# A change to a kernel

A Trainium2 kernel in Tile for eight cores. Each change is traced through the code before it is run; then its result is given, and at the end why.

## The inputs

From the reference program:

~~~python
kernel_name = 'mk_hybrid_d1_jaxref_r8_c45269'
~~~

The reference program's inputs, by name, type and shape, before any split over the cores:

~~~text
L0_attn_a_x: bfloat16 [4, 512, 128]
L0_attn_a_W: bfloat16 [400, 128]
L0_attn_b_Wi: bfloat16 [128, 128]
L0_attn_b_Wf: bfloat16 [128, 128]
L0_attn_b_Wg: bfloat16 [128, 128]
L0_attn_b_conv_i: bfloat16 [128, 4]
L0_attn_b_conv_f: bfloat16 [128, 4]
L0_attn_b_g_norm_weight: bfloat16 [128]
L0_attn_b_Wo: bfloat16 [128, 128]
L0_ffn_gate_w: bfloat16 [8, 128]
L0_ffn_expert_bias: bfloat16 [8]
L0_ffn_w1: bfloat16 [8, 128, 352]
L0_ffn_w2: bfloat16 [8, 352, 128]
L0_ffn_w3: bfloat16 [8, 128, 352]
~~~

## The kernel

This version passes the check below.

~~~python
import numpy as np
import ml_dtypes
from contextlib import ExitStack
import concourse.bass as bass
import concourse.tile as tile
from concourse import mybir
BF, F16, F32 = mybir.dt.bfloat16, mybir.dt.float16, mybir.dt.float32
U32, I32 = mybir.dt.uint32, mybir.dt.int32
A = mybir.AluOpType
AF = mybir.ActivationFunctionType
AX = mybir.AxisListType
PSUM = bass.MemoryType.PSUM
GROUP = [list(range(8))]
EPS = 1e-7
LN_EPS = 1e-5
MAX_F = float(np.exp(72.0))
MAX_RS = 4.0
MIN_NORM, MAX_NORM = 1e-5, 1e37
def input_shard_spec():
    return {"L0_attn_a_x": (("core_a", "core_b"), None, None)}
def _consts():
    i = np.arange(128)
    u, s = i[:, None], i[None, :]
    ident = np.eye(128)
    cen = np.eye(128) - 1.0 / 128
    m1 = ((u > 63) & (u <= s)).astype(float) - ((u <= 63) & (u > s)).astype(float)
    h = np.repeat((i > 63).astype(float)[:, None], 128, 1)
    return np.concatenate([ident, cen, -m1, h, np.ones((128, 128))], 1).astype(ml_dtypes.bfloat16)
def _parity():
    out = []
    for p in range(2):
        u = np.arange(128)[:, None]
        tok = 2 * np.arange(64)[None, :] + p
        pref = (u <= tok).astype(float)
        m1 = ((u > 63) & (u <= tok)).astype(float) - ((u <= 63) & (u > tok)).astype(float)
        h = np.repeat((u > 63).astype(float), 64, 1)
        one, z = np.ones((128, 64)), np.zeros((128, 64))
        out.append(np.concatenate([m1, h, z, m1, pref, one, z, pref], 1))
    return np.stack(out, 1).astype(ml_dtypes.bfloat16)
def _maskbits():
    u = np.arange(128)[:, None]
    out = np.full((128, 2, 198), 0x7FFFFFFF, np.uint32)
    low = np.full((128, 2, 2), MIN_NORM, np.float32)
    low[0, 0, 0] = 3e-8
    out[:, :, 196:198] = low.view(np.uint32)
    for p in range(2):
        tok = 2 * np.arange(64)[None, :] + p
        out[:, p, 0:64] = np.where(u <= tok, 0x7FFFFFFF, 0)
        out[:, p, 128:192] = (u == tok).astype(np.float32).view(np.uint32)
        for j in range(4):
            out[:, p, 192 + j] = ((np.arange(128) // 8) % 4 == j).astype(np.float32).view(np.uint32)
    return out
def _slow():
    u, j = np.arange(128)[:, None], np.arange(768)[None, :]
    tri = (np.arange(128)[None, :] >= u).astype(float)
    hm = (u // 8 == np.arange(16)[None, :]).astype(float)
    tab = np.concatenate([np.zeros((128, 384)), tri, np.ones((128, 384)), hm], 1).astype(ml_dtypes.bfloat16)
    msk = np.stack([np.where(j - 256 <= 2 * u + p, 0.0, -1e30) for p in range(2)]).astype(ml_dtypes.bfloat16)
    return tab, msk
def kernel(tc, ins, outs):
    nc = tc.nc
    g = {k[3:]: v for k, v in ins.items()}
    x_d, out = g["attn_a_x"], outs[0]
    V, S, G, T = nc.vector, nc.scalar, nc.gpsimd, nc.tensor
    cst_d = nc.inline_tensor(_consts(), name="cst_tab")
    par_d = nc.inline_tensor(_parity(), name="par_tab")
    mb_d = nc.inline_tensor(_maskbits(), name="mb_tab")
    slow_tab, slow_msk = _slow()
    st_d = nc.inline_tensor(slow_tab, name="slow_tab")
    sm_d = nc.inline_tensor(slow_msk, name="slow_msk")
    ET = mybir.EngineType
    with ExitStack() as ctx:
        ctx.enter_context(tc.manual_schedule(engines={ET.PE, ET.Activation, ET.DVE, ET.Pool, ET.SP}))
        cp = ctx.enter_context(tc.tile_pool(name="cp", bufs=1))
        us = ctx.enter_context(tc.tile_pool(name="us", bufs=4))
        fh = ctx.enter_context(tc.tile_pool(name="fh", bufs=3))
        ps = ctx.enter_context(tc.tile_pool(name="ps", bufs=1, space=PSUM))
        pre = [""]
        sb = lambda shape, dt, name: cp.tile(shape, dt, name=pre[0] + name)
        psS = lambda name: ps.tile([128, 512], F32, name=name, tag="S", bufs=4)
        psM = lambda name, shape=(128, 512), dt=F32: ps.tile(list(shape), dt, name=name, tag="M", bufs=1)
        psO = lambda name, shape=(128, 512), dt=F32: ps.tile(list(shape), dt, name=name, tag="O", bufs=3)
        cst = sb([128, 640], BF, "cst")
        S.dma_start(out=cst[:, 0:256], in_=cst_d[:, 0:256])
        w_n = sb([100, 4, 128], BF, "w_n")
        nc.sync.dma_start(out=w_n[:], in_=g["attn_a_W"].rearrange("(p k) c -> p k c", k=4))
        xn = sb([128, 4, 128], BF, "xn")
        nc.sync.dma_start(out=xn[:], in_=x_d[0].rearrange("(k p) c -> p k c", p=128))
        junk = sb([128, 512], BF, "junk")
        V.memset(junk[:], 0.0)
        S.preload_act_table_set("natural_log_exp_and_others")
        def warm(n, dst=None):
            if dst is None:
                dst = psS("warm")[:]
            for _ in range(n):
                T.matmul(dst, junk[:, 0:128], junk[:, 0:dst.shape[-1]], start=True, stop=True)
        warm(6)
        pid = nc.partition_id()
        par_i = pid % 2
        mb2 = sb([128, 2, 198], U32, "mb2")
        nc.sync.dma_start(out=mb2[:], in_=mb_d[:])
        nc.sync.dma_start(out=cst[:, 256:640], in_=cst_d[:, 256:640])
        par2 = sb([128, 2, 512], BF, "par2")
        nc.sync.dma_start(out=par2[:], in_=par_d[:])
        gw_n = sb([8, 128], BF, "gw_n")
        nc.sync.dma_start(out=gw_n[:], in_=g["ffn_gate_w"][:, :])
        xo = sb([128, 2, 128], BF, "xo")
        nc.sync.dma_start(out=xo[:], in_=x_d[0].rearrange("(t i q) c -> q i t c", t=2, q=2)[bass.ds(par_i, 1)].rearrange("o i t c -> (o i) t c"))
        ebias = sb([128, 8], BF, "ebias")
        nc.sync.dma_start(out=ebias[:], in_=g["ffn_expert_bias"].rearrange("(o e) -> o e", o=1).broadcast_to([128, 8]))
        w1t = sb([128, 8, 384], BF, "w1t")
        w3t = sb([128, 8, 384], BF, "w3t")
        w2t = sb([128, 8, 3, 128], BF, "w2t")
        nc.sync.dma_start(out=w1t[:, :, 0:352], in_=g["ffn_w1"].rearrange("e d f -> d e f"))
        nc.sync.dma_start(out=w3t[:, :, 0:352], in_=g["ffn_w3"].rearrange("e d f -> d e f"))
        hw = {}
        for nm in ["Wf", "Wi", "Wg", "Wo"]:
            hw[nm] = sb([128, 128], BF, "h" + nm)
            nc.sync.dma_start(out=hw[nm][:], in_=g["attn_b_" + nm][:, :])
        cb = {}
        for nm in ["conv_f", "conv_i"]:
            cb[nm] = sb([128, 128, 4], BF, "cb" + nm)
            nc.sync.dma_start(out=cb[nm][:], in_=g["attn_b_" + nm].rearrange("(o d) k -> o d k", o=1).broadcast_to([128, 128, 4]))
        gnw = sb([128, 1], BF, "gnw")
        nc.sync.dma_start(out=gnw[:], in_=g["attn_b_g_norm_weight"].rearrange("(d o) -> d o", o=1))
        for c in range(3):
            n = 128 if c < 2 else 96
            nc.sync.dma_start(out=w2t[0:n, :, c, :], in_=g["ffn_w2"][:, c * 128:c * 128 + n, :].rearrange("e f d -> f e d"))
        ident, CEN, M1N, HH, ONE = (cst[:, 128 * k:128 * k + 128] for k in range(5))
        one_col = sb([128, 1], F32, "one_col")
        eps_ln = sb([128, 1], F32, "eps_ln")
        mhalf = sb([128, 1], F32, "mhalf")
        one32 = sb([128, 128], F32, "one32")
        KTq = sb([128, 4, 512], F16, "KTq")
        G.memset(KTq[:], 0.0)
        V.memset(one_col[:], 1.0)
        V.memset(eps_ln[:], LN_EPS)
        V.memset(mhalf[:], -0.5)
        V.memset(one32[:], 1.0)
        P1 = sb([128, 16, 128], F16, "P1")
        P5 = sb([128, 16, 128], F16, "P5")
        G.memset(P1[:, :, 0:64], 0.0)
        G.memset(P5[:, :, 0:64], 0.0)
        G.memset(w1t[:, :, 352:384], 0.0)
        G.memset(w3t[:, :, 352:384], 0.0)
        G.memset(w2t[96:128, :, 2, :], 0.0)
        EO = sb([128, 2, 258], F16, "EO")
        G.memset(EO[:, :, 0:2], 0.0)
        def vabs(o, i):
            V.tensor_scalar(out=o.bitcast(U32), in0=i.bitcast(U32), scalar1=0x7FFFFFFF, scalar2=None, op0=A.bitwise_and)
        wps = psM("wps", (128, 4, 128), BF)
        for k in range(4):
            T.transpose(wps[:, k, 0:100], w_n[:, k, :], ident[0:100, 0:100])
        WT = sb([128, 400], BF, "WT")
        S.copy(out=WT[:].rearrange("c (p k) -> c k p", k=4), in_=wps[:, :, 0:100])
        xps = psO("xps", (128, 512), BF)
        for k in range(4):
            T.transpose(xps[:, k * 128:(k + 1) * 128], xn[:, k, :], ident)
        st = sb([128, 4, 6], F32, "st")
        mv = sb([128, 4, 2], F32, "mv")
        rs = sb([128, 4], F32, "rs")
        for k in range(4):
            V.bn_stats(out=st[:, k, :], in_=xn[:, k, :])
        for k in range(4):
            V.bn_aggr(out=mv[:, k, :], in_=st[:, k, :])
        xT = sb([128, 512], BF, "xT")
        V.tensor_copy(out=xT[:], in_=xps[:])
        wc = psS("wc")
        T.matmul(wc[:, 0:400], CEN, WT[:], start=True, stop=True)
        Wh = sb([128, 400], BF, "Wh")
        Wl = sb([128, 400], BF, "Wl")
        S.copy(out=Wh[:], in_=wc[:, 0:400])
        S.activation(out=rs[:], in_=mv[:, :, 1], func=AF.Ln, bias=eps_ln[:])
        S.activation(out=rs[:], in_=rs[:], func=AF.Exp, scale=-0.5)
        tab = sb([128, 198], U32, "tab")
        V.tensor_scalar(out=tab[:], in0=mb2[:, bass.ds(par_i, 1), :].rearrange("p o f -> p (o f)"), scalar1=0x7FFFFFFF,
                        scalar2=None, op0=A.bitwise_and)
        mA = tab[:, 0:128]
        own = tab[:, 128:192].bitcast(F32)
        mq = tab[:, 192:196].bitcast(F32)
        low = tab[:, 196:198].bitcast(F32)
        dgr = sb([128, 4, 64], F32, "dgr")
        V.tensor_tensor(out=dgr[:], in0=own.unsqueeze(1).broadcast_to([128, 4, 64]),
                        in1=rs[:].unsqueeze(2).broadcast_to([128, 4, 64]), op=A.mult)
        V.tensor_tensor(out=Wl[:], in0=wc[:, 0:400], in1=Wh[:], op=A.subtract)
        prs = sb([128, 512], BF, "prs")
        G.tensor_copy(out=prs[:], in_=par2[:, bass.ds(par_i, 1), :].rearrange("p o f -> p (o f)"))
        DA, DB, PA, PB = (prs[:, 128 * k:128 * k + 128] for k in range(4))
        kps, qps, rps = psS("kps"), psS("qps"), psM("rps")
        xqT = xT[:].rearrange("c (i q) -> c q i", q=2)[:, bass.ds(par_i, 1), :].rearrange("c o i -> c (o i)")
        T.matmul(qps[:, 0:256], Wh[:, 0:128], xqT, start=True, stop=False)
        T.matmul(kps[:], Wh[:, 128:256], xT[:], start=True, stop=False)
        gwT = sb([128, 8], F32, "gwT")
        gp = psO("gwp", (128, 8), BF)
        T.transpose(gp[:], gw_n[:], ident[0:8, 0:8])
        gb = sb([128, 8], BF, "gb")
        S.copy(out=gb[:], in_=gp[:])
        gc = psO("gwc", (128, 8))
        T.matmul(gc[:], CEN, gb[:], start=True, stop=True)
        S.copy(out=gwT[:], in_=gc[:])
        T.matmul(rps[:, 0:256], one32[:], dgr[:].rearrange("p a b -> p (a b)"), start=True, stop=True)
        T.matmul(qps[:, 0:256], Wl[:, 0:128], xqT, start=False, stop=True)
        T.matmul(kps[:], Wl[:, 128:256], xT[:], start=False, stop=True)
        rr = sb([128, 256], F32, "rr")
        S.copy(out=rr[:], in_=rps[:, 0:256])
        for q in (0, 1, 2, 3):
            S.copy(out=KTq[32 * q:32 * q + 32, q, :], in_=kps[32 * q:32 * q + 32, :])
        QT = sb([128, 4, 256], F16, "QT")
        Qs = sb([128, 256], F16, "Qs")
        V.tensor_tensor(out=Qs[:], in0=qps[:, 0:256], in1=rr[:], op=A.mult)
        for j in range(4):
            V.tensor_scalar(out=QT[:, j, :], in0=Qs[:], scalar1=mq[:, j:j + 1], scalar2=None, op0=A.mult)
        es = sb([128, 4], F32, "es")
        rs2 = sb([128, 4], F32, "rs2")
        rs3 = sb([128, 4], F32, "rs3")
        G.tensor_tensor(out=rs2[:], in0=rs[:], in1=rs[:], op=A.mult)
        G.tensor_tensor(out=rs3[:], in0=rs2[:], in1=rs[:], op=A.mult)
        V.reciprocal(out=es[:], in_=rs[:])
        G.tensor_scalar(out=es[:], in0=es[:], scalar1=EPS, scalar2=None, op0=A.mult)
        vg = [psO("vg%d" % i, (128, 2, 256)) for i in range(2)]
        for k in range(4):
            o = vg[k // 2][:, k % 2, 0:144]
            T.matmul(o, xT[:, k * 128:(k + 1) * 128], Wh[:, 256:400], start=True, stop=False)
            T.matmul(o, xT[:, k * 128:(k + 1) * 128], Wl[:, 256:400], start=False, stop=True)
        z = sb([128, 4, 16], F32, "z")
        az = sb([128, 4, 16], F32, "az")
        lg = sb([128, 4, 16], F32, "lg")
        lh = sb([128, 4, 16], BF, "lh")
        ll = sb([128, 4, 16], BF, "ll")
        fx = sb([128, 160], F32, "fx")
        f2 = fx[:, 0:64].rearrange("p (k h) -> p k h", k=4)
        e2 = fx[:, 64:160].rearrange("p (c h) -> p c h", c=6)
        Vf = sb([128, 4, 16, 9], F32, "Vf")
        Vh = sb([128, 4, 16, 9], BF, "Vh")
        Vl = sb([128, 4, 16, 9], BF, "Vl")
        f2r = sb([128, 4, 16], F32, "f2r")
        ok = sb([128, 64], F32, "ok")
        okn = sb([128, 2, 2, 16], F32, "okn")
        okr = sb([128, 4], F32, "okr")
        okm = sb([128, 2], BF, "okm")
        def fold(n):
            G.tensor_tensor(out=ok[:, 0:n // 2], in0=ok[:, 0:n // 2], in1=ok[:, n // 2:n], op=A.mult)
        def ok_exponents():
            G.tensor_scalar(out=ok[:], in0=fx[:, 0:64], scalar1=MAX_F, scalar2=None, op0=A.is_le)
            G.tensor_scalar(out=okr[:], in0=rs[:], scalar1=MAX_RS, scalar2=None, op0=A.is_le)
            fold(64)
            fold(32)
        def ok_norms(t, norm):
            G.tensor_scalar(out=okn[:, t, 0], in0=norm, scalar1=MAX_NORM, scalar2=None, op0=A.is_le)
            G.tensor_scalar(out=okn[:, t, 1], in0=norm, scalar1=low[:, t:t + 1], scalar2=None, op0=A.is_ge)
            for b in range(2):
                G.tensor_tensor(out=ok[:, 0:16], in0=ok[:, 0:16], in1=okn[:, t, b], op=A.mult)
        def ok_sum(o):
            fold(16)
            fold(8)
            G.tensor_tensor(out=ok[:, 0:4], in0=ok[:, 0:4], in1=okr[:], op=A.mult)
            G.tensor_tensor(out=okm[:], in0=ok[:, 0:2], in1=ok[:, 2:4], op=A.mult)
            T.matmul(o, ONE, okm[:], start=True, stop=True)
        def values():
            for i in range(2):
                V.tensor_tensor(out=z[:, 2 * i:2 * i + 2], in0=vg[i][:, :, 128:144],
                                in1=rs[:, 2 * i:2 * i + 2].unsqueeze(2).broadcast_to([128, 2, 16]), op=A.mult)
            vabs(az[:], z[:])
            S.activation(out=az[:], in_=az[:], func=AF.Exp, scale=-1.0)
            S.activation(out=az[:], in_=az[:], func=AF.Ln, bias=one_col[:])
            yield
            V.scalar_tensor_tensor(out=lh[:], in0=z[:], scalar=0.0, in1=az[:], op0=A.min, op1=A.subtract)
            V.scalar_tensor_tensor(out=lg[:], in0=z[:], scalar=0.0, in1=az[:], op0=A.min, op1=A.subtract)
            V.tensor_tensor(out=ll[:], in0=lg[:], in1=lh[:], op=A.subtract)
            yield
            fe = psM("fe")
            T.matmul(fe[:, 0:64], M1N, lh[:].rearrange("p a b -> p (a b)"), start=True, stop=False)
            T.matmul(fe[:, 0:64], M1N, ll[:].rearrange("p a b -> p (a b)"), start=False, stop=True)
            combos = [[(DA, 0), (PB, 1)], [(DB, 1)],
                      [(HH, 0), (ONE, 1), (PA, 2), (PB, 3)], [(HH, 1), (PA, 2), (PB, 3)], [(DA, 2), (PB, 3)], [(DB, 3)]]
            for ci, cl in enumerate(combos):
                mm = [(m, l[:, k, :]) for (m, k) in cl for l in (lh, ll)]
                for n_, (m, r) in enumerate(mm):
                    T.matmul(fe[:, 64 + 16 * ci:80 + 16 * ci], m, r, start=(n_ == 0), stop=(n_ == len(mm) - 1))
            S.activation(out=fx[:], in_=fe[:, 0:160], func=AF.Exp)
            yield
            V.tensor_tensor(out=f2r[:], in0=f2, in1=rs3[:].unsqueeze(2).broadcast_to([128, 4, 16]), op=A.mult)
            G.tensor_tensor(out=Vf[:, :, :, 8], in0=f2, in1=rs2[:].unsqueeze(2).broadcast_to([128, 4, 16]), op=A.mult)
            for i in range(2):
                for k in (2 * i, 2 * i + 1):
                    V.tensor_tensor(out=Vf[:, k, :, 0:8], in0=vg[i][:, k % 2, 0:128].rearrange("p (h d) -> p h d", d=8),
                                    in1=f2r[:, k, :].unsqueeze(2).broadcast_to([128, 16, 8]), op=A.mult)
                V.tensor_copy(out=Vh[:, 2 * i:2 * i + 2], in_=Vf[:, 2 * i:2 * i + 2])
                G.tensor_tensor(out=Vl[:, 2 * i:2 * i + 2], in0=Vf[:, 2 * i:2 * i + 2], in1=Vh[:, 2 * i:2 * i + 2], op=A.subtract)
            ok_exponents()
            yield
        Pt = [sb([128, 16, 128], F16, "P0"), P1] + [sb([128, 16, 128], F16, "P%d" % i) for i in (2, 3, 4)] + [P5]
        CB = [(0, 0, 128, True), (1, 64, 128, True), (0, 128, 256, False), (1, 128, 256, False),
              (2, 128, 256, True), (3, 192, 256, True)]
        O = {}
        ORDER = [(0, 0), (0, 1), (2, 0), (1, None), (2, 1), (3, 0), (3, 1), (4, 0), (4, 1), (5, None)]
        sc_t = {}
        def scores_pe(ci, h2):
            kb, c0, c1, masked = CB[ci]
            res = []
            for b in range(2):
                s_ = psS("s")
                qs = (2 * b, 2 * b + 1) if h2 is None else (2 * h2 + b,)
                n = 4 * (c1 - c0)
                for i, q in enumerate(qs):
                    T.matmul(s_[:, i * n:(i + 1) * n], KTq[:, q, kb * 128:(kb + 1) * 128], QT[:, :, c0:c1], start=True, stop=True)
                res.append(s_)
            return res
        us_t = {}
        def scores_abs(g_, b, eng="V"):
            kb, c0, c1, masked = CB[ORDER[g_][0]]
            n = c1 - c0
            nh = 512 // n
            if g_ not in us_t:
                us_t[g_] = us.tile([128, 1024], F32, name="u")
            ub, src = us_t[g_][:, 512 * b:512 * b + 512], sc_t[g_][b]
            if eng == "A":
                S.activation(out=ub, in_=src[:], func=AF.Abs)
            elif masked:
                m = mA[:, 0:n].unsqueeze(1).broadcast_to([128, nh, n])
                V.tensor_tensor(out=ub.rearrange("p (j n) -> p j n", n=n).bitcast(U32),
                                in0=src[:].rearrange("p (j n) -> p j n", n=n).bitcast(U32), in1=m, op=A.bitwise_and)
            else:
                vabs(ub, src[:])
        def scores_sq(g_, half=None):
            ci, h2 = ORDER[g_]
            kb, c0, c1, masked = CB[ci]
            n = c1 - c0
            h0, nh = (0, 16) if h2 is None else (8 * h2, 8)
            u = us_t[g_][:]
            if half is not None:
                nh //= 2
                h0 += half * nh
                u = u[:, 512 * half:512 * half + 512]
            S.activation(out=Pt[ci][:, h0:h0 + nh, 128 - n:128], in_=u.rearrange("p (h n) -> p h n", n=n),
                         func=AF.Square, bias=es[:, kb:kb + 1])
        def pv(g_, half=None):
            ci, h2 = ORDER[g_]
            kb = CB[ci][0]
            hs = list(range(16) if h2 is None else range(8 * h2, 8 * h2 + 8))
            if half is not None:
                hs = hs[half * len(hs) // 2:(half + 1) * len(hs) // 2]
            for h in hs:
                o = O[ci // 2][:, ci % 2, h * 9:h * 9 + 9]
                T.matmul(o, Pt[ci][:, h, :], Vh[:, kb, h, :], start=True, stop=False)
                T.matmul(o, Pt[ci][:, h, :], Vl[:, kb, h, :], start=False, stop=True)
        x1 = [sb([128, 128], F32, "x1_%d" % t) for t in range(2)]
        def combine(t):
            ow = []
            for i in ([0] if t == 0 else [1, 2]):
                o_ = sb([128, 2, 16, 9], F32, "Os%d" % i)
                V.tensor_tensor(out=o_[:].rearrange("p a h d -> p (a h) d"), in0=O[i][:].rearrange("p a (h d) -> p (a h) d", d=9),
                                in1=e2[:, 2 * i:2 * i + 2, :].rearrange("p a h -> p (a h)").unsqueeze(2).broadcast_to([128, 32, 9]), op=A.mult)
                V.tensor_tensor(out=o_[:, 0], in0=o_[:, 0], in1=o_[:, 1], op=A.add)
                ow.append(o_)
                yield
            o_ = ow[0]
            if t == 1:
                V.tensor_tensor(out=o_[:, 0], in0=o_[:, 0], in1=ow[1][:, 0], op=A.add)
            rn = sb([128, 16], F32, "rn%d" % t)
            y = sb([128, 16, 8], F32, "y%d" % t)
            V.reciprocal(out=rn[:], in_=o_[:, 0, :, 8])
            V.tensor_tensor(out=y[:], in0=o_[:, 0, :, 0:8], in1=rn[:].unsqueeze(2).broadcast_to([128, 16, 8]), op=A.mult)
            V.tensor_tensor(out=x1[t][:], in0=y[:].rearrange("p h d -> p (h d)"), in1=xo[:, t, :], op=A.add)
            ok_norms(t, o_[:, 0, :, 8])
            yield
        def slow_attention():
            tb = sb([128, 912], BF, "tb")
            mk = sb([128, 768], BF, "mk")
            nc.sync.dma_start(out=tb[:], in_=st_d[:])
            nc.sync.dma_start(out=mk[:], in_=sm_d[bass.ds(par_i, 1)].rearrange("o p f -> (o p) f"))
            tri = sb([128, 912], F32, "tri")
            V.tensor_copy(out=tri[:], in_=tb[:])
            xh = sb([128, 4, 128], F32, "xh")
            pt = psS("xhT")
            for k in range(4):
                V.tensor_scalar(out=xh[:, k, :], in0=xn[:, k, :], scalar1=mv[:, k, 0:1], scalar2=rs[:, k:k + 1], op0=A.subtract, op1=A.mult)
                T.transpose(pt[:, 128 * k:128 * k + 128], xh[:, k, :], id32[:])
            xhT = sb([128, 512], F32, "xhT")
            V.tensor_copy(out=xhT[:], in_=pt[:])
            W32 = sb([128, 400], F32, "W32")
            V.tensor_copy(out=W32[:], in_=WT[:])
            Q32, K32, V32 = sb([128, 256], F32, "Q32"), sb([128, 512], F32, "K32"), sb([128, 4, 128], F32, "V32")
            pq, pk, pv_ = psS("pq"), psS("pk"), psS("pv")
            T.matmul(pq[:, 0:256], W32[:, 0:128], xhT[:].rearrange("c (i q) -> c q i", q=2)[:, bass.ds(par_i, 1), :].rearrange("c o i -> c (o i)"),
                     start=True, stop=True)
            V.tensor_copy(out=Q32[:], in_=pq[:, 0:256])
            T.matmul(pk[:], W32[:, 128:256], xhT[:], start=True, stop=True)
            V.tensor_copy(out=K32[:], in_=pk[:])
            for k in range(4):
                T.matmul(pv_[:, 128 * k:128 * k + 128], xhT[:, 128 * k:128 * k + 128], W32[:, 256:384], start=True, stop=True)
            V.tensor_copy(out=V32[:].rearrange("p k c -> p (k c)"), in_=pv_[:])
            eps = sb([128, 1], F32, "eps")
            V.memset(eps[:], EPS)
            col = lambda nm: fh.tile([128, 1], F32, name="slow" + nm, bufs=2)
            for h in range(16):
                gl = us.tile([128, 4, 128], F32, name="gl", bufs=2)
                V.tensor_scalar(out=gl[:], in0=lg[:, :, h].unsqueeze(2).broadcast_to([128, 4, 128]), scalar1=-1.0, scalar2=None, op0=A.mult)
                pg = psO("pg")
                for k in range(4):
                    T.matmul(pg[:], gl[:, k, :], tri[:, 384 - 128 * k:896 - 128 * k], start=(k == 0), stop=(k == 3))
                for t in range(2):
                    nk = 256 * (t + 1)
                    qm = fh.tile([128, 128], F32, name="qm", bufs=2)
                    V.tensor_scalar(out=qm[:], in0=Q32[:, 128 * t:128 * t + 128], scalar1=tri[:, 896 + h:897 + h], scalar2=None, op0=A.mult)
                    ps_ = psS("slowS")
                    T.matmul(ps_[:, 0:nk], qm[:], K32[:, 0:nk], start=True, stop=True)
                    zt = us.tile([128, 512], F32, name="zt", bufs=2)
                    zz = zt[:, 0:nk]
                    vabs(zz, ps_[:, 0:nk])
                    S.activation(out=zz, in_=zz, func=AF.Ln, bias=eps[:])
                    V.scalar_tensor_tensor(out=zz, in0=zz, scalar=2.0, in1=pg[:, 0:nk], op0=A.mult, op1=A.add)
                    V.tensor_tensor(out=zz, in0=zz, in1=mk[:, 256 - 256 * t:512], op=A.add)
                    mx, sm = col("mx"), col("sm")
                    V.tensor_reduce(out=mx[:], in_=zz, axis=AX.X, op=A.max)
                    V.tensor_scalar(out=mx[:], in0=mx[:], scalar1=-1.0, scalar2=None, op0=A.mult)
                    S.activation(out=zz, in_=zz, func=AF.Exp, bias=mx[:])
                    V.tensor_reduce(out=sm[:], in_=zz, axis=AX.X, op=A.add)
                    V.reciprocal(out=sm[:], in_=sm[:])
                    pT = psS("slowT")
                    for k in range(nk // 128):
                        T.transpose(pT[:, 128 * k:128 * k + 128], zt[:, 128 * k:128 * k + 128], id32[:])
                    zT = us.tile([128, 512], F32, name="zT", bufs=2)
                    V.tensor_copy(out=zT[:, 0:nk], in_=pT[:, 0:nk])
                    po = psM("slowO", (128, 8))
                    for k in range(nk // 128):
                        T.matmul(po[:], zT[:, 128 * k:128 * k + 128], V32[:, k, 8 * h:8 * h + 8], start=(k == 0), stop=(k == nk // 128 - 1))
                    V.scalar_tensor_tensor(out=x1[t][:, 8 * h:8 * h + 8], in0=po[:], scalar=sm[:], in1=xo[:, t, 8 * h:8 * h + 8], op0=A.mult, op1=A.add)
        ebf = sb([128, 8], F32, "ebf")
        id32 = sb([128, 128], F32, "id32")
        id16 = sb([128, 128], F16, "id16")
        G.tensor_copy(out=ebf[:], in_=ebias[:])
        G.tensor_copy(out=id32[:], in_=ident)
        G.tensor_copy(out=id16[:], in_=ident)
        def rstd(x, nm):
            s6 = sb([128, 6], F32, nm + "s6")
            m2 = sb([128, 2], F32, nm + "m2")
            ve = sb([128, 1], F32, nm + "ve")
            r = sb([128, 1], F32, nm + "r")
            V.bn_stats(out=s6[:], in_=x)
            V.bn_aggr(out=m2[:], in_=s6[:])
            V.tensor_scalar(out=ve[:], in0=m2[:, 1:2], scalar1=LN_EPS, scalar2=None, op0=A.add)
            G.tensor_tensor(out=r[:], in0=ve[:], in1=mhalf[:], op=A.pow)
            return m2, r
        def prologue(x, nm, res):
            M = psM(nm + "M")
            T.transpose(M[:, 0:128], x[:], id32[:])
            xTr = sb([128, 128], F32, nm + "xT")
            S.copy(out=xTr[:], in_=M[:, 0:128])
            m2, r = rstd(x[:], nm)
            T.matmul(M[:, 128:136], xTr[:], gwT[:], start=True, stop=True)
            res.append(M)
            yield
            x16 = sb([128, 128], F16, nm + "x16")
            mx = sb([128, 1], F32, nm + "mx")
            V.tensor_reduce(out=mx[:], in_=M[:, 128:136], axis=AX.X, op=A.max)
            yield
            d = sb([128, 8], F32, nm + "d")
            ex = sb([128, 8], F32, nm + "ex")
            sm = sb([128, 1], F32, nm + "sm")
            V.tensor_scalar(out=d[:], in0=M[:, 128:136], scalar1=mx[:], scalar2=r[:], op0=A.subtract, op1=A.mult)
            if nm == "m0":
                S.activation(out=ex[:], in_=d[:], func=AF.Exp, accum_out=sm[:])
            else:
                th = sb([128, 8], F32, nm + "th")
                S.activation(out=th[:], in_=d[:], func=AF.Tanh, scale=0.5)
            V.tensor_scalar(out=x16[:], in0=x[:], scalar1=m2[:, 0:1], scalar2=r[:], op0=A.subtract, op1=A.mult)
            yield
            if nm != "m0":
                V.tensor_scalar(out=d[:], in0=th[:], scalar1=-1.0, scalar2=1.0, op0=A.mult, op1=A.add)
                V.reciprocal(out=d[:], in_=d[:])
                V.scalar_tensor_tensor(out=ex[:], in0=th[:], scalar=1.0, in1=d[:], op0=A.add, op1=A.mult, accum_out=sm[:])
            sbi = sb([128, 8], F32, nm + "sbi")
            m8 = sb([128, 8], F32, nm + "m8")
            ws = sb([128, 8], F32, nm + "ws")
            rsm = sb([128, 1], F32, nm + "rsm")
            V.scalar_tensor_tensor(out=sbi[:], in0=ebf[:], scalar=sm[:], in1=ex[:], op0=A.mult, op1=A.add)
            V.reciprocal(out=rsm[:], in_=sm[:])
            V.max(out=m8[:], in_=sbi[:])
            V.tensor_scalar(out=ex[:], in0=ex[:], scalar1=rsm[:], scalar2=None, op0=A.mult)
            V.scalar_tensor_tensor(out=ws[:], in0=sbi[:], scalar=m8[:, 1:2], in1=ex[:], op0=A.is_ge, op1=A.mult)
            if nm == "m0":
                S.preload_act_table_set("silu_and_others")
            yield
            dg = fh.tile([128, 8, 128], F16, name="dg", bufs=2)
            for e in (0, 3, 1, 2, 7, 4, 5, 6):
                if nm == "m0" and e in (3, 7):
                    G.tensor_scalar(out=dg[:, e, :], in0=id16[:], scalar1=ws[:, e:e + 1], scalar2=None, op0=A.mult)
                elif nm != "m0" and e in (3, 6, 7):
                    S.activation(out=dg[:, e, :], in_=id16[:], func=AF.Copy, scale=ws[:, e:e + 1])
                else:
                    V.tensor_scalar(out=dg[:, e, :], in0=id16[:], scalar1=ws[:, e:e + 1], scalar2=None, op0=A.mult)
            xs = fh.tile([128, 8, 128], F16, name="xs", bufs=2)
            xp = [psS(nm + "xp") for b in range(2)]
            for b in range(2):
                T.matmul(xp[b][:], x16[:], dg[:, 4 * b:4 * b + 4, :].rearrange("p e n -> p (e n)"), start=True, stop=True)
            yield
            S.copy(out=xs[:, 0:4, :], in_=xp[0][:].rearrange("p (e n) -> p e n", e=4))
            (S.copy if nm == "m1" else V.tensor_copy)(out=xs[:, 4:8, :], in_=xp[1][:].rearrange("p (e n) -> p e n", e=4))
            res[0] = xs
            yield
        def ffn(res, x, xout, nm):
            xs = res[0]
            acc = psO(nm + "acc", (128, 128))
            hhs = {}
            def w2(un):
                for n_ in range(4):
                    e, c = (4 * un + n_) // 3, (4 * un + n_) % 3
                    T.matmul(acc[:], hhs[un][:, n_ * 128:(n_ + 1) * 128], w2t[:, e, c, :],
                             start=(un == 0 and n_ == 0), stop=(un == 5 and n_ == 3))
            abuf = {}
            def up(un):
                ch = [((4 * un + n_) // 3, (4 * un + n_) % 3) for n_ in range(4)]
                abuf[un] = a = [psS(nm + "a%d" % b) for b in range(2)]
                for b, w_ in enumerate((w1t, w3t)):
                    for n_, (e, c) in enumerate(ch):
                        T.matmul(a[b][:, n_ * 128:(n_ + 1) * 128], w_[:, e, c * 128:(c + 1) * 128], xs[:, e, :], start=True, stop=True)
            up(0)
            yield
            for un in range(6):
                if un < 5:
                    up(un + 1)
                if un:
                    w2(un - 1)
                a = abuf[un]
                sl = fh.tile([128, 512], F32, name="sl")
                hhs[un] = fh.tile([128, 512], F16, name="hh")
                S.activation(out=sl[:], in_=a[0][:], func=AF.Silu)
                V.tensor_tensor(out=hhs[un][:], in0=sl[:], in1=a[1][:], op=A.mult)
                yield
            w2(5)
            V.tensor_tensor(out=xout, in0=acc[:], in1=x[:], op=A.add)
            yield
        cw = {}
        wo = sb([128, 128], F16, "wo")
        def hgrn_weights():
            for nm, cn in (("Wf", "conv_f"), ("Wi", "conv_i")):
                cw[nm] = sb([128, 4, 128], F16, "cw" + nm)
                for k in range(4):
                    G.tensor_tensor(out=cw[nm][:, k, :], in0=hw[nm][:], in1=cb[cn][:, :, k], op=A.mult)
            gn32 = sb([128, 1], F32, "gn32")
            G.tensor_scalar(out=gn32[:], in0=gnw[:], scalar1=-0.5, scalar2=None, op0=A.mult)
            G.tensor_scalar(out=wo[:], in0=hw["Wo"][:], scalar1=gn32[:], scalar2=None, op0=A.mult)
        x2 = [sb([128, 128], F32, "x2_%d" % t) for t in range(2)]
        x3 = [sb([128, 128], F32, "x3_%d" % t) for t in range(2)]
        x4 = [sb([128, 128], BF, "x4_%d" % t) for t in range(2)]
        sg = [sb([128, 128], F32, "sg_%d" % t) for t in range(2)]
        hS = sb([128, 512], F32, "hS")
        every = [sb([128, 8, 128 + 2 * t], F16, "every%d" % t) for t in range(2)]
        mines = [sb([128, 128 + 2 * t], F16, "mine%d" % t) for t in range(2)]
        flag = sb([128, 1], I32, "flag")
        fin = [sb([128, 8, 128], BF, "fin%d" % t) for t in range(2)]
        def send(t, cc):
            nm = "l2%d" % t
            m2, r = rstd(x2[t][:], nm)
            yield
            xh = sb([128, 128], F16, nm + "xh")
            V.tensor_scalar(out=xh[:], in0=x2[t][:], scalar1=m2[:, 0:1], scalar2=r[:], op0=A.subtract, op1=A.mult)
            tp = psM(nm + "tp", (128, 512), F16)
            T.transpose(tp[:, 0:128], xh[:], id16[:])
            yield
            mine = mines[t]
            V.tensor_copy(out=mine[:, 0:128], in_=tp[:, 0:128])
            cc.remote_dma_broadcast_einops(every[t][:], mine[:], remote_sem=cc.sems[t], repeat="R p f -> S p R f")
            yield
            gp = psM(nm + "gp")
            T.matmul(gp[:, 0:128], hw["Wg"][:], mine[:, 0:128], start=True, stop=True)
            S.activation(out=sg[t][:], in_=gp[:, 0:128], func=AF.Silu)
            yield
        def hgrn(t, cc):
            nm = "hg%d" % t
            cc.wait_inc(cc.sems[t], 16, acquire=[every[t][:]])
            ev = every[t][:, :, 0:128].rearrange("p (b q) f -> p b q f", q=2)
            V.tensor_copy(out=EO[:, :, 2 + 128 * t:130 + 128 * t], in_=ev[:, bass.ds(pid // 2, 1), :, :].rearrange("p o q f -> p (o q) f"))
            b0 = 2 + 128 * t
            E_ = lambda sh: EO[:, 0, b0 - sh:b0 + 128 - sh]
            O_ = lambda sh: EO[:, 1, b0 - sh:b0 + 128 - sh]
            taps = [[(3, E_(0)), (2, O_(1)), (1, E_(1)), (0, O_(2))], [(3, O_(0)), (2, E_(0)), (1, O_(1)), (0, E_(1))]]
            Th = sb([128, 256], F32, nm + "Th")
            Fg = sb([128, 256], F32, nm + "Fg")
            si = sb([128, 256], F32, nm + "si")
            il = lambda t_: t_[:].rearrange("p (i q) -> p q i", q=2)
            pr = []
            for wn in ("Wf", "Wi"):
                pr.append(psS(nm + wn))
                for q in range(2):
                    for n_, (k, rhs) in enumerate(taps[q]):
                        T.matmul(pr[-1][:, 128 * q:128 * q + 128], cw[wn][:, k, :], rhs, start=(n_ == 0), stop=(n_ == 3))
                yield
            S.activation(out=il(Th), in_=pr[0][:, 0:256].rearrange("p (q i) -> p q i", q=2), func=AF.Tanh, scale=0.5)
            S.activation(out=il(si), in_=pr[1][:, 0:256].rearrange("p (q i) -> p q i", q=2), func=AF.Silu)
            yield
            V.tensor_scalar(out=Fg[:], in0=Th[:], scalar1=0.5, scalar2=0.5, op0=A.mult, op1=A.add)
            V.scalar_tensor_tensor(out=si[:], in0=Th[:], scalar=1.0, in1=si[:], op0=A.subtract, op1=A.mult)
            V.tensor_tensor_scan(out=hS[:, 256 * t:256 * t + 256], data0=Fg[:], data1=si[:],
                                 initial=(0.0 if t == 0 else hS[:, 255:256]), op0=A.mult, op1=A.add)
            yield
            ho = hS[:, 256 * t:256 * t + 256].rearrange("p (i q) -> p q i", q=2)[:, bass.ds(par_i, 1), :].rearrange("p o i -> p (o i)")
            sq = sb([128, 128], F32, nm + "sq")
            o2 = sb([128, 128], F16, nm + "o2")
            S.activation(out=sq[:], in_=ho, func=AF.Square)
            V.tensor_tensor(out=o2[:], in0=ho, in1=sg[t][:], op=A.mult)
            op_ = psS(nm + "op")
            T.matmul(op_[:, 128:129], sq[:], one_col[:], start=True, stop=True)
            T.matmul(op_[:, 0:128], o2[:], wo[:], start=True, stop=True)
            yield
            ve = sb([128, 1], F32, nm + "ve")
            r = sb([128, 1], F32, nm + "r")
            V.tensor_scalar(out=ve[:], in0=op_[:, 128:129], scalar1=0.25 / 128, scalar2=LN_EPS, op0=A.mult, op1=A.add)
            G.tensor_tensor(out=r[:], in0=ve[:], in1=mhalf[:], op=A.pow)
            yield
            V.scalar_tensor_tensor(out=x3[t][:], in0=op_[:, 0:128], scalar=r[:], in1=x2[t][:], op0=A.mult, op1=A.add)
            yield
        def gather_send(t, cc):
            cc.remote_dma_broadcast_einops(fin[t][:], x4[t][:], remote_sem=cc.sems[2 + t], repeat="R p f -> S p R f")
        def gather_out(t, cc):
            cc.wait_inc(cc.sems[2 + t], 16, acquire=[fin[t][:]])
            nc.sync.dma_start(out=out.rearrange("b (t i q) c -> t i b (q c)", t=2, q=2)[t],
                              in_=fin[t][:].rearrange("p (b q) c -> p b (q c)", q=2))
        def mix(*gens, pat):
            for c in pat:
                next(gens[int(c)], None)
            for ge in gens:
                for _ in ge:
                    pass
        G_ = {}
        def run(text):
            for w in text.split():
                if w[0] == "W":
                    for i in range(3):
                        if i not in O:
                            O[i] = psO("O%d" % i, (128, 2, 144))
                    warm(int(w[1:]), O[2][:].rearrange("p a b -> p (a b)"))
                elif w[0] == "R":
                    O[3] = psO("warmO")
                elif w[0] == "w":
                    if 3 not in O:
                        O[3] = psO("warmO")
                    warm(int(w[1:]), O[3][:])
                elif w[0] in "SEQP":
                    half = None
                    if w[-1] in "ab":
                        half, w = "ab".index(w[-1]), w[:-1]
                    gi = int(w[1:].rstrip("x"))
                    if w[0] == "S":
                        sc_t[gi] = scores_pe(*ORDER[gi])
                    elif w[0] == "E":
                        for b in ([0, 1] if half is None else [half]):
                            scores_abs(gi, b, "A" if w[-1] == "x" else "V")
                    elif w[0] == "Q":
                        scores_sq(gi, half)
                    else:
                        for i in range(3):
                            if i not in O:
                                O[i] = psO("O%d" % i, (128, 2, 144))
                        pv(gi, half)
                else:
                    for _ in range(int(w[1:] or 1)):
                        next(G_[w[0]], None)
        r0, r1, r2, r3 = [], [], [], []
        G_.update(v=values(), c=combine(0), p=prologue(x1[0], "m0", r0), d=combine(1), q=prologue(x1[1], "m1", r1))
        run("S0 S1 v E0 S2 Q0 v2 E1 S3 W6 E2x S4 Q1 v")
        hgrn_weights()
        run("E3 S5 Q3 E4 P0 P1 P3 S6 Q2 E5 S7 W2 Q4 E6x S8 W2 P2 c2 P4 Q5 E7a p S9 P5 W2 E7b Q6 p P6 E8a p E8b Q7 P7 w2 E9a E9b Q8 P8 w3 Q9a Q9b p w2")
        run("P9a P9b p d2 p")
        with tc.collective(replica_groups=GROUP, shared_outs=[every[0][:], every[1][:], fin[0][:], fin[1][:]], sems=4) as cc:
            G_.update(f=ffn(r0, x1[0], x2[0][:], "f0"), g=ffn(r1, x1[1], x2[1][:], "f1"), s=send(0, cc), t=send(1, cc), h=hgrn(0, cc), i=hgrn(1, cc))
            run("f d f q f q2 f q2 f2")
            oks = psM("oks")
            ok_sum(oks[:, 0:2])
            V.tensor_scalar(out=mines[1][:, 128:130], in0=oks[:, 0:2], scalar1=127.5, scalar2=None, op0=A.is_le)
            run("q g f2")
            run("g s g2 s g s2 g3")
            run("t h t h w2 h t h w2 t h w2 i i w2 h h")
            G_.update(p=prologue(x3[0], "n0", r2), q=prologue(x3[1], "n1", r3))
            run("w2 i h p i p w2 p i i p w2 i q p p")
            G_.update(f=ffn(r2, x3[0], x4[0][:], "g0"), g=ffn(r3, x3[1], x4[1][:], "g1"))
            run("R f2 q f q2 f q f q f q g f2")
            gather_send(0, cc)
            run("g9")
            gather_send(1, cc)
            V.tensor_reduce(out=flag[:], in_=every[1][:, :, 128:130], axis=AX.XY, op=A.max)
            gather_out(0, cc)
            gather_out(1, cc)
        unsafe = nc.values_load(flag[0:1, 0:1], engines=(ET.PE, ET.Activation, ET.DVE, ET.Pool, ET.SP), min_val=0, max_val=1)
        with tc.If(unsafe > 0):
            pre[0] = "slow_"
            slow_attention()
            with tc.collective(replica_groups=GROUP, shared_outs=[every[0][:], every[1][:], fin[0][:], fin[1][:]], sems=4) as cc:
                for t in range(2):
                    res = []
                    mix(prologue(x1[t], "m%d" % t, res), pat="")
                    mix(ffn(res, x1[t], x2[t][:], "f%d" % t), send(t, cc), pat="0" * 9)
                for t in range(2):
                    res = []
                    mix(hgrn(t, cc), pat="")
                    mix(prologue(x3[t], "n%d" % t, res), pat="")
                    mix(ffn(res, x3[t], x4[t][:], "g%d" % t), pat="")
                    gather_send(t, cc)
                    gather_out(t, cc)
~~~

## The check

Each version is built for the chip and then run in the instruction-level simulator with its race detector on. The run must end, and the outputs must be finite and agree with the reference within bounds. A version can fail by a data race, a semaphore race, a deadlock, NaN or inf, wrong values, a read of memory that it has not written, or a refusal by the build. The simulator fills memory that was never written with NaN and refuses most reads of bytes that still belong to an earlier tile. Tile gives a tile its slot at its first write; tiles of one tag take their slots in the order in which the code first writes them, while other ready work may be reordered; a deadlock over slots is found when the kernel is built. The race detector takes semaphore waits and drains, with what follows from them, as order. Queue order serves between TensorE's matmuls and transposes, except in the row-tile case below; on another engine it does not order a compute instruction's write after an earlier compute instruction's read, whatever the distance. It also counts as data races, when nothing orders them, two engines on one PSUM bank and 32-partition quadrant, reads included; two matmuls from different row tiles of one tiling mode into one bank and quadrant; and two Pool instructions in which different Q7 cores both read or both write the same 16 partitions, the cores being counted from each operand's start partition. A wait on an engine's compute instruction covers its earlier compute instructions. Most reads of SBUF or PSUM bytes last written under another tensor's name are refused, padding included.

## Change 1, to the kernel above

~~~diff
--- before.py
+++ after.py
@@ -491,7 +491,7 @@
                 else:
                     V.tensor_scalar(out=dg[:, e, :], in0=id16[:], scalar1=ws[:, e:e + 1], scalar2=None, op0=A.mult)
             xs = fh.tile([128, 8, 128], F16, name="xs", bufs=2)
-            xp = [psS(nm + "xp") for b in range(2)]
+            xp = [psS(nm + "xp"), psS(nm + "xp")] if nm[1] == "0" else [psM(nm + "xp"), psO(nm + "xp")]
             for b in range(2):
                 T.matmul(xp[b][:], x16[:], dg[:, 4 * b:4 * b + 4, :].rearrange("p e n -> p (e n)"), start=True, stop=True)
             yield
@@ -526,6 +526,7 @@
                 sl = fh.tile([128, 512], F32, name="sl")
                 hhs[un] = fh.tile([128, 512], F16, name="hh")
                 S.activation(out=sl[:], in_=a[0][:], func=AF.Silu)
+                yield
                 V.tensor_tensor(out=hhs[un][:], in0=sl[:], in1=a[1][:], op=A.mult)
                 yield
             w2(5)
@@ -572,6 +573,7 @@
             cc.wait_inc(cc.sems[t], 16, acquire=[every[t][:]])
             ev = every[t][:, :, 0:128].rearrange("p (b q) f -> p b q f", q=2)
             V.tensor_copy(out=EO[:, :, 2 + 128 * t:130 + 128 * t], in_=ev[:, bass.ds(pid // 2, 1), :, :].rearrange("p o q f -> p (o q) f"))
+            yield
             b0 = 2 + 128 * t
             E_ = lambda sh: EO[:, 0, b0 - sh:b0 + 128 - sh]
             O_ = lambda sh: EO[:, 1, b0 - sh:b0 + 128 - sh]
@@ -592,6 +594,7 @@
             yield
             V.tensor_scalar(out=Fg[:], in0=Th[:], scalar1=0.5, scalar2=0.5, op0=A.mult, op1=A.add)
             V.scalar_tensor_tensor(out=si[:], in0=Th[:], scalar=1.0, in1=si[:], op0=A.subtract, op1=A.mult)
+            yield
             V.tensor_tensor_scan(out=hS[:, 256 * t:256 * t + 256], data0=Fg[:], data1=si[:],
                                  initial=(0.0 if t == 0 else hS[:, 255:256]), op0=A.mult, op1=A.add)
             yield
@@ -661,23 +664,21 @@
         G_.update(v=values(), c=combine(0), p=prologue(x1[0], "m0", r0), d=combine(1), q=prologue(x1[1], "m1", r1))
         run("S0 S1 v E0 S2 Q0 v2 E1 S3 W6 E2x S4 Q1 v")
         hgrn_weights()
-        run("E3 S5 Q3 E4 P0 P1 P3 S6 Q2 E5 S7 W2 Q4 E6x S8 W2 P2 c2 P4 Q5 E7a p S9 P5 W2 E7b Q6 p P6 E8a p E8b Q7 P7 w2 E9a E9b Q8 P8 w3 Q9a Q9b p w2")
-        run("P9a P9b p d2 p")
+        run("E3 S5 Q3 E4 P0 P1 P3 S6 Q2 E5 S7 W2 Q4 E6x S8 W2 P2 c2 P4 Q5 E7a p S9 P5 W2 E7b Q6 p P6 E8a p E8b Q7 P7 w2 E9a E9b Q8 P8 w1 Q9a Q9b p")
+        run("P9a w1 P9b p d2 p")
         with tc.collective(replica_groups=GROUP, shared_outs=[every[0][:], every[1][:], fin[0][:], fin[1][:]], sems=4) as cc:
             G_.update(f=ffn(r0, x1[0], x2[0][:], "f0"), g=ffn(r1, x1[1], x2[1][:], "f1"), s=send(0, cc), t=send(1, cc), h=hgrn(0, cc), i=hgrn(1, cc))
-            run("f d f q f q2 f q2 f2")
+            run("f f d f f q f f q q q q f f q f f g f f f f")
             oks = psM("oks")
             ok_sum(oks[:, 0:2])
             V.tensor_scalar(out=mines[1][:, 128:130], in0=oks[:, 0:2], scalar1=127.5, scalar2=None, op0=A.is_le)
-            run("q g f2")
-            run("g s g2 s g s2 g3")
-            run("t h t h w2 h t h w2 t h w2 i i w2 h h")
+            run("g g s g g s g g s g g s g g g g h g")
             G_.update(p=prologue(x3[0], "n0", r2), q=prologue(x3[1], "n1", r3))
-            run("w2 i h p i p w2 p i i p w2 i q p p")
+            run("R t h h h h t t h h t w2 h h p i i i p i p i i p i w1 p i i q p")
             G_.update(f=ffn(r2, x3[0], x4[0][:], "g0"), g=ffn(r3, x3[1], x4[1][:], "g1"))
-            run("R f2 q f q2 f q f q f q g f2")
+            run("f f q f f q q f f q f f q f f g f f f f")
             gather_send(0, cc)
-            run("g9")
+            run("g15")
             gather_send(1, cc)
             V.tensor_reduce(out=flag[:], in_=every[1][:, :, 128:130], axis=AX.XY, op=A.max)
             gather_out(0, cc)
~~~

### Trace

1. The hunks, in order.
 - `prologue`: `xp` keeps two "S" tiles for "m0" and "n0"; for "m1" and "n1" it becomes one "M" tile (bufs 1) and one "O" tile (bufs 3).
 - `ffn`: a `yield` between the Silu and the multiply.
 - `hgrn`: a `yield` after the `EO` copy, and another before the scan.
 - Attention run strings: two fewer trailing warm matmuls, one `w1` moved between P9a and P9b.
 - Collective run strings: rewritten for the new step counts; `g9` becomes `g15`; `R` moves to the start of the hgrn run.

2. Step counts. `ffn` has up(0), then two stops for each of six units, then the tail: 1+12+1 = 14. `hgrn` has EO, Wf, Wi, activations, Fg/si, scan, op_, ve, x3 = 9. `prologue` stays 6, `send` 4, `combine(1)` 3.
 Do the strings exhaust them? First run, f: 2+2+2+2+2+4 = 14. q: 1+4+1 = 6. d: two in the attention run, one here. g: 1, then 2+2+2+2+4+1 = 13, total 14. s: 4. h: 1+4+2+2 = 9. t: 1+2+1 = 4. i: 3+1+2+1+2 = 9. p for n0: 6. q for n1: 1+1+2+1+1 = 6. Last f: 14; g: 1 + up to 15. Every body is finished, so no `x2`, `x3` or `x4` is left unwritten.

3. Producer before consumer. `xs = res[0]` runs at a generator's first step; before that `res[0]` might be the PSUM tile M. f1 follows p6. In the first run g1 comes after the sixth q; in the last run the sixth q also precedes g. q1 follows d3, which writes `x1[1]`. s1 follows f14, which writes `x2[0]`; t1 follows g14. p1 comes after h9, and q1 for n1 after i9. The scan for t=1 reads `hS[:, 255:256]`: h6 precedes i6. `sg[1]` is written at t4, before i7. `mines[1][:, 128:130]` is written after `ok_sum`, before t3 sends it, and d3 has done `ok_norms`. All close.

4. Tag M, one slot. m1M is written at q1 and last read at q3 by `in0=M[:, 128:136]`. Then `psM("m1xp")` is written at q5 and read by `S.copy` at q6. `oks` follows q6, then l20tp (s2, read s3), l20gp (s4), l21tp, l21gp, n0M (p1 to p3), n1M (q1 to q3), n1xp (q5, q6). No tile is needed after its successor's first write.

5. Tag O, three slots. At `P9a w1 P9b` the live tiles are O[1], O[2] and warmO: three. O[0] was read at c2. d2 reads O[1] and O[2], and no later `w` uses that warmO, since `R` precedes the next. Then f0acc, m1xp and f1acc: at most three, with m1xp gone at q6. The new warmO is written at `w2` and `w1`; n1xp, g0acc and g1acc come later. The warm matmul between P9a and P9b has start=True in its own bank, so its cleared zero region cannot touch O[2]: the Trainium skill's PSUM page limits the cleared bits to the bank and quadrants written.

6. Tag S, four slots, where the new yield could bite. f1 takes a0 (two), f2 takes a1 (two): four. f3 multiplies and releases a0[1]; f4 takes a2. At a middle trip, f8 takes a4 while a3 is still due its Silu, and f9 finishes a3.
 The suspicion is at g1, which follows f10. f10 issued up(5), w2(3) and silu4. Live: a4[1], a5[0], a5[1]. g1 wants two more, making five. Is that a cycle? g's second tile needs the release from mult4, which comes at f11.

7. Following the wait: mult4 is a VectorE instruction reading `sl` (silu4, already queued on ScalarE) and a4[1] (matmuls already ahead on TensorE). Its output hh slot needs w2(1), long queued. Nothing in front of mult4 on VectorE needs g's up(0). TensorE simply holds g's second tile until mult4 ends; w2(4), silu5 and mult5 follow. The engines have separate queues, so this wait is satisfied. The passing code also had such a shape: at its f5, up(4) met a3 and m1xp both live and waited for silu3 and mult3, written afterwards. Hence a stall, not a deadlock; the same reasoning holds for the last run.

8. S in the hgrn run: Wf and Wi tiles (h2, h3, read at h4), op_ (h7, read h8, h9), the i pair (i2, i3, read i4), op_ (i7), then the two n0xp tiles at p5: three live until i9. This fits.

9. SBUF rings. `sl` and `hh` have three slots; `hh[un]` lives until w2(un), one unit later. `dg` and `xs` have two: n0's xs at p6 needs the f xs, last read by up(5) at f10; n1's xs needs the g xs, last read at g10. Closed.

10. Cross-core order. h1 now stands before g14, so the `EO` copy on VectorE waits for sems[0] ahead of the `x2[1]` add. sems[0] depends only on s3 of all cores, issued earlier in the common program. i1 waits for sems[1] after t3. No core waits for a send behind its own wait, and semaphores and their amounts are unchanged.

11. `EO` accesses: i1 writes columns 130:258, while h's taps read at most 0:130. i's taps reach back to 128, written at h1. Across the new yields, Tile's tracked dependencies still carry `Fg`, `si` and `hS`.

12. Legality: `xp` is [128, 512] fp32, one bank, matmul N = 512. ScalarE and VectorE read it; Pool does not. Each bank is fully written before it is read, and the M and O banks differ from any bank in use by others.

13. Slow branch: `pat="0" * 9` advances `ffn` only nine of fourteen steps, but `mix` drains gens in order, so `ffn` ends before `send` starts and `x2[t]` exists. m1 and n1 there use M and O with nothing else live.

14. Forecast: no fault met. The riskiest new access is g's up(0) taking a fifth S tile at g1; `V.tensor_tensor(out=hhs[un][:], in0=sl[:], in1=a[1][:], op=A.mult)` for unit 4 frees the slot without needing that matmul. A pass is expected.

Verdict before the run: it passes the check (chance of passing: 86 in 100).

### Result

The version passed the check.

## Why change 1 passed

A near version deadlocked:

~~~text
concourse.bass_interp.DeadlockException: Deadlock detected!
Tile n0xp_1203 (needed by I-1205, InstMatmult from kernel.py::496) is waiting for a slot of tag 'M' of pool 'ps' (bufs=1); all of that tag's slots are held by n1M_1172.
If the tiles on a line above must be live at the same time, raise bufs= for their tag or give some of them another tag.
Core 0, ins I-1206, InstMatmult from kernel.py::496 deadlocked waiting for instruction I-1205, InstMatmult from kernel.py::496 to start in instruction I-1206
Core 0, ins I-1207, InstTensorCopy from kernel.py::498 deadlocked waiting for instruction I-1205, InstMatmult from kernel.py::496 to complete in instruction I-1207
[cut]
~~~

From that version to this one:

~~~diff
--- before.py
+++ after.py
@@ -492,5 +492,5 @@
                     V.tensor_scalar(out=dg[:, e, :], in0=id16[:], scalar1=ws[:, e:e + 1], scalar2=None, op0=A.mult)
             xs = fh.tile([128, 8, 128], F16, name="xs", bufs=2)
-            xp = [psS(nm + "xp"), psS(nm + "xp")] if nm == "m0" else [psM(nm + "xp"), psO(nm + "xp")]
+            xp = [psS(nm + "xp"), psS(nm + "xp")] if nm[1] == "0" else [psM(nm + "xp"), psO(nm + "xp")]
             for b in range(2):
                 T.matmul(xp[b][:], x16[:], dg[:, 4 * b:4 * b + 4, :].rearrange("p e n -> p (e n)"), start=True, stop=True)
@@ -669,5 +669,5 @@
         with tc.collective(replica_groups=GROUP, shared_outs=[every[0][:], every[1][:], fin[0][:], fin[1][:]], sems=4) as cc:
             G_.update(f=ffn(r0, x1[0], x2[0][:], "f0"), g=ffn(r1, x1[1], x2[1][:], "f1"), s=send(0, cc), t=send(1, cc), h=hgrn(0, cc), i=hgrn(1, cc))
-            run("f f d f f q f f q q q q f f q f f g f f f")
+            run("f f d f f q f f q q q q f f q f f g f f f f")
             oks = psM("oks")
             ok_sum(oks[:, 0:2])
@@ -675,7 +675,7 @@
             run("g g s g g s g g s g g s g g g g h g")
             G_.update(p=prologue(x3[0], "n0", r2), q=prologue(x3[1], "n1", r3))
-            run("t h h h h t t h h t w2 h h p i i i p i p i i p w1 i q i i q p p")
+            run("R t h h h h t t h h t w2 h h p i i i p i p i i p i w1 p i i q p")
             G_.update(f=ffn(r2, x3[0], x4[0][:], "g0"), g=ffn(r3, x3[1], x4[1][:], "g1"))
-            run("f f q f f q q f f q f f q f f g f f f")
+            run("f f q f f q q f f q f f q f f g f f f f")
             gather_send(0, cc)
             run("g15")
~~~

The easiest place to break is tag M, which has `bufs=1`, while n0 and n1 overlap. `nm[1] == "0"` keeps both n0xp tiles on S.

The near version's `nm == "m0"` sent n0xp's first tile to `psM` and its second to `psO`. Its run string `i q i i q p p` did n1's first two steps, then n0's fifth and sixth. n1M took the M slot at the first q. Its last reads come at n1's third step, through `in0=M[:, 128:136]`, which is written after n0's sixth step. The message says n0xp_1203 waits for the slot held by n1M_1172, with I-1206 and I-1207 behind I-1205. The closing link is likely VectorE's copy of `xp[1]`, queued ahead of n1M's last read; the printed message is cut there.

In this version M passes from n0M to n1M to n1xp, and each tile's last read is written before the next tile's first write. On S, n0xp's two tiles meet only i's `op_`: three of four slots.

The new order alone would likely not have saved M (not run): n0xp would be written at p5 and n1M at q1, but n0xp's `S.copy` comes at p6, behind n1's `S.copy(out=xTr[:], in_=M[:, 0:128])` on ScalarE.

The deciding rule, one live M tile taken at first write, comes from the code, the stated check and the message.

On a chip. No chip run of this version is shown, and a pass in the simulator leaves that open.

The trace in hindsight. The forecast was right. Steps 4 and 8 decided it together: the M chain contains n1xp but no n0xp, and n0xp is counted on S with three tiles live. Step 14 instead ranked the fifth S tile at g1 as riskiest; the pass settles that it is only a wait, since mult4 is not queued behind g's matmul.

Step 1 is false in "two fewer trailing warm matmuls, one `w1` moved": `w3` became `w1`, the final `w2` went, and a `w1` was added, so five matmuls became two, three fewer in all. Nothing rests on it.

The other counts hold: 14 `ffn` steps, 9 `hgrn` steps, 6 prologue steps, and f10 before g1.

To carry over. When interleaved generators move a tile to a one-slot PSUM tag, write out that tag's first writes and last reads across all generators in program order. Check that no tile's last read sits on an engine queue behind work that needs the next tile.
